# A change to a kernel

A Trainium2 kernel in raw Bass. Each change is traced through the code before it is run; then its result is given, and at the end why.

## The inputs

From the reference program:

~~~python
kernel_name = 'mk_sandwich_d1_jaxref_r8_2d8a92'
~~~

The reference program's inputs, by name, type and shape:

~~~text
L0_attn_x: float32 [2, 1024, 128]
L0_attn_w_in: float32 [384, 128]
L0_attn_kernel_offsets: float32 [16, 16]
L0_attn_kernel_amplitudes: float32 [16, 16]
L0_attn_kernel_sharpness: float32 [16, 16]
L0_ffn_ln1_w: float32 [128]
L0_ffn_ln1_b: float32 [128]
L0_ffn_w_qkv: float32 [128, 384]
L0_ffn_w_proj: float32 [128, 128]
L0_ffn_ln2_w: float32 [128]
L0_ffn_ln2_b: float32 [128]
L0_ffn_gate_w: float32 [128, 8]
L0_ffn_gate_b: float32 [8]
L0_ffn_w1: float32 [8, 128, 512]
L0_ffn_w2: float32 [8, 512, 128]
~~~

## The kernel

This version passes the check below. Parts that the changes do not touch are left out, as marked.

~~~python
import concourse.bass as bass
from concourse import mybir
from contextlib import ExitStack
import numpy as np
def sandwich_kernel(nc, x, w_in, offsets, amplitudes, sharpness, ln1_w, ln1_b, w_qkv, w_proj,
                    ln2_w, ln2_b, gate_w, gate_b, w1, w2, out):
    fp32, bf16 = mybir.dt.float32, mybir.dt.bfloat16
    ALU, ACT, AX = mybir.AluOpType, mybir.ActivationFunctionType, mybir.AxisListType
    B, L, D = x.shape
    P = 128
    T = B * L
    TT = T // P
    H = offsets.shape[0]
    NK = offsets.shape[1]
    DH = D // H
    SCALE = float(np.float32(1.0) / np.sqrt(np.float32(DH)))
    EPS = 1e-5
    E, _, HID = w1.shape
    HC = HID // P
    U = B * H
    QB = L // P
    N = 512
    G = T // N
    TG = N // P
# ... lines 25 to 31 stand in the diff
    SKW = 2 * L - 32
    VM = 32
    NS = (T - E) // P + E
    BODIES = -(-NS // 4)
    LAST = NS - 4 * (BODIES - 1)
    tokens_dram = nc.dram_tensor("tokens", (T, D), fp32, kind="Internal").ap()
# ... lines 38 to 43 stand in the diff
    with ExitStack() as ctx:
        def sb(name, shape, dt=fp32):
            return ctx.enter_context(nc.sbuf_tensor(name, shape, dt))
        def sem(name):
            return ctx.enter_context(nc.semaphore(name))
        x_res = sb("x_res", [P, TT, D])
        y_res = sb("y_res", [P, TT, D])
        norm = sb("norm", [P, TT, D])
        feat = sb("feat", [P, T])
        v_nat = sb("v_nat", [P, TT, D])
        q_rows = sb("q_rows", [P, 2, T], bf16)
        k_rows = sb("k_rows", [P, 2, T], bf16)
        tables = sb("tables", [P, 4096])
        bias_tab = tables[:, 0:2 * TAW].rearrange("p (s c) -> p s c", s=2)
        more_rows = sb("more_rows", [P, 2, 2, T], bf16)
        skew = feat[:, :].bitcast(bf16).rearrange("p (s c) -> p s c", s=2)
        no_use = [y_res[:, n * TG:(n + 1) * TG, :].rearrange("p t d -> p (t d)").bitcast(bf16) for n in range(2)]
# ... lines 61 to 67 stand in the diff
        bias_rest = prob_mem[:, 6144 + N:6144 + 2 * N]
        bias_parts = prob_mem[:, 7168:7168 + 3 * N // 2].bitcast(bf16).rearrange("p (t n) -> p t n", t=3)
        parts = prob_mem[:, 8192:14336].bitcast(bf16).rearrange("p (s t n) -> p s t n", s=2, t=3)
        rest = prob_mem[:, 14336:16384].rearrange("p (r s n) -> p r s n", r=2, s=2)
        WE = 2 * HID
        at = [0]
        def inside(n):
            at[0] += n
            return prob_mem[:, at[0] - n:at[0]]
# ... lines 77 to 84 left out
        o_ring = sb("o_ring", [P, 2, L // 4])
# ... lines 86 to 95 left out
        amp_sel = sb("amp_sel", [P, 2, VM])
        ident = sb("ident", [P, P])
        ident_b = sb("ident_b", [P, P], bf16)
        eps_col = sb("eps_col", [P, 1])
        order = sb("order", [P, E])
        stats = sb("stats", [P, TT, 6])
        meanvar = sb("meanvar", [P, TT, 2])
# ... lines 103 to 109 stand in the diff
        max_parts = sb("max_parts", [P, 2, 3 * QB], bf16)
        max_rows = sb("max_rows", [3 * QB, 2, P], bf16)
        gate = sb("gate", [P, TT, E])
        gate_max = sb("gate_max", [P, TT, 1])
        onehot = sb("onehot", [P, TT + 1, E], bf16)
        before = sb("before", [P, P], bf16)
# ... lines 116 to 140 left out
        expert_u = sb("expert_u", [P, NS], mybir.dt.uint32)
        token_u = sb("token_u", [P, NS], mybir.dt.uint32)
        bank = ctx.enter_context(nc.psum_tensor("bank", [P, 8, N], fp32))
# ... lines 144 to 150 stand in the diff
        bias_loaded = sem("bias_loaded")
        w_in_loaded = sem("w_in_loaded")
        weights_loaded = sem("weights_loaded")
# ... lines 154 to 179 left out
        q_mm = [sem(f"q{a}_mm") for a in range(2)]
        k_mm = [sem(f"k{a}_mm") for a in range(2)]
        v_mm = [sem(f"v{a}_mm") for a in range(2)]
# ... lines 183 to 187 left out
        parts_stored = [sem(f"parts{a}_stored") for a in range(2)]
        first_loaded = [sem(f"first{a}_loaded") for a in range(2)]
        qk_loaded = [[sem(f"qk{a}_loaded{s}") for s in range(4)] for a in range(2)]
# ... lines 191 to 194 left out
        sa_done = [sem(f"sa{a}_done") for a in range(2)]
        max_done = [sem(f"max{a}_done") for a in range(2)]
        sb_done = [sem(f"sb{a}_done") for a in range(2)]
        exp_done = [sem(f"exp{a}_done") for a in range(2)]
# ... lines 199 to 207 stand in the diff
        mrow_stored = [sem(f"mrow{a}_stored") for a in range(2)]
        mrow_loaded = [[sem(f"mrow{a}_loaded{s}") for s in range(2)] for a in range(2)]
        proj_mm = sem("proj_mm")
# ... lines 211 to 235 left out
        past_wait_dve = sem("past_wait_dve")
# ... lines 237 to 242 left out
        def norm_group_out(eng, n, g):
            eng.wait_ge(ln_out_dve, dve_tiles_before(n) + (g + 1) * (TG - ACT_TILES[n]))
            eng.wait_ge(ln_out_act, act_tiles_before(n) + (g + 1) * ACT_TILES[n])
        WARM = 12
        MAX_AT = 2
# ... lines 248 to 250 left out
        def entry(ul, kb, f):
            return ul * EU + 2 * kb + f + (kb > MAX_AT)
        def out_entry(ul):
            return ul * EU + OUT
        def b_bank(n):
            n %= EU * UB
            return SB[n % 3 if n < EU * UB - 1 else 1]
        def bank_user(n):
            m = n - 1
            while b_bank(m) is not b_bank(n):
# ... lines 261 to 277 stand in the diff
        @block.sync
        def _(sp):
            x_tiles = x.rearrange("b (t p) d -> p (b t) d", p=P)
            for g in range(G):
                sp.dma_start(x_res[:, g * TG:(g + 1) * TG, :], x_tiles[:, g * TG:(g + 1) * TG, :]).then_inc(x_loaded[g], 16)
# ... lines 283 to 289 left out
            sp.dma_start(gate_b_sb[:], bass.AP(gate_b.tensor, gate_b.offset, [[0, P], [1, E]])).then_inc(weights_loaded, 16)
            for n, v in enumerate((ln1_w, ln1_b, ln2_w, ln2_b)):
                sp.dma_start(ln_par[:, n:n + 1], v.rearrange("(d o) -> d o", o=1)).then_inc(weights_loaded, 16)
            def store_bias():
                sp.wait_ge(bias_out, 1)
                for c in range(4):
                    sp.dma_start(bias_dram[:, c * N:(c + 1) * N], bias_row[VM * c:VM * c + H, :]).then_inc(bias_stored, 16)
            def store_parts(a, groups):
                for g in groups:
# ... lines 299 to 307 left out
                    if a == 0 and g == 1:
                        sp.wait_ge(bias_stored, 16 * 4)
                        for half in range(2):
                            table_of(sp, 0, 0, half)
                        sp.wait_ge(bias_split, 4)
                        for c in range(4):
                            sp.dma_start(bp_dram[:, :, c * N:(c + 1) * N], bias_parts[VM * c:VM * c + H]).then_inc(bias_parts_stored, 16)
                sp.wait_ge(parts_stored[a], 16 * 4 * (groups[-1] + 1))
            def rows_of(a, h, slot, loaded, which=(0, 1), lo=0, hi=T):
# ... lines 317 to 327 stand in the diff
                store_parts(a, range(G // 2))
                rows_of(a, 0, 0, first_loaded[a], lo=0, hi=L)
                store_parts(a, range(G // 2, G))
                rows_of(a, 0, 0, qk_loaded[a][0], lo=L, hi=T)
# ... lines 332 to 338 left out
            def maxima_of(a, u, ul):
                sp.wait_ge(max_copied[a], u + 1)
                head_slot, b = (ul // B) % 4, ul % B
                sp.dma_start(maxima_dram[ul % 2], max_rows[:, ul % 2, :]).then_inc(mrow_stored[a], 16)
                sp.wait_ge(mrow_stored[a], 16 * (u + 1))
                maxima = maxima_dram[ul % 2].rearrange("(p q) c -> p (q c)", p=3)
# ... lines 345 to 350 stand in the diff
                    for ul in range(UB):
                        u = UB * i + ul
                        hl = ul // B
                        if a == 0 and not (last and hl >= 2):
# ... lines 355 to 362 stand in the diff
                        if first and ul < B:
                            rows_of(a, ul + 2, ul + 2, qk_loaded[a][ul + 2])
                        elif not (last and ul >= B):
                            if ul % B == 0:
                                sp.wait_ge(sb_done[a], 2 * QB * u)
                            rows_of(a, 4 * i + hl + 3, (hl + 3) % 4, qk_loaded[a][(hl + 3) % 4], which=(ul % B,))
                        if a == 1 and first:
                            experts_of(ul)
                body(0, first=True)
# ... lines 372 to 377 stand in the diff
            stage(1)
            token_tiles = tokens_dram.rearrange("(t p) d -> p t d", p=P)
            for g in range(G):
                norm_group_out(sp, 4, g)
                sp.dma_start(token_tiles[:, g * TG:(g + 1) * TG, :], norm[:, g * TG:(g + 1) * TG, :]).then_inc(tokens_stored, 16)
            sp.wait_ge(y_scattered, 16 * NS)
            moe_tiles = moe_dram[0:T].rearrange("(t p) d -> p t d", p=P)
            for g in range(G):
                sp.dma_start(norm[:, g * TG:(g + 1) * TG, :], moe_tiles[:, g * TG:(g + 1) * TG, :]).then_inc(y_loaded[g], 16)
            out_tiles = out.rearrange("b (t p) d -> p (b t) d", p=P)
            for g in range(G):
                sp.wait_ge(out_ready, g + 1)
                sp.dma_start(out_tiles[:, g * TG:(g + 1) * TG, :], norm[:, g * TG:(g + 1) * TG, :]).then_inc(out_stored, 16)
            sp.wait_ge(out_stored, 16 * G)
        @block.gpsimd
        def _(pool):
            steps = [0]
            def chain(ins):
                steps[0] += 1
                ins.then_inc(pool_step, 1)
# ... lines 398 to 401 left out
            chain(nc.gpsimd.affine_select(out=ident[:], in_=ident[:], compare_op=ALU.not_equal, fill=1.0, base=0,
                                          pattern=[[-1, P]], channel_multiplier=1))
            nc.gpsimd.tensor_copy(ident_b[:], ident[:]).then_inc(ident_ready, 1)
            nc.gpsimd.memset(eps_col[:], EPS).then_inc(ident_ready, 1)
            chain(nc.gpsimd.memset(amp_sel[:], 1.0))
            chain(nc.gpsimd.affine_select(out=amp_sel[:], in_=amp_sel[:], compare_op=ALU.is_ge, fill=0.0, base=0,
                                          pattern=[[P, 2], [-NK, VM]], channel_multiplier=1))
            nc.gpsimd.affine_select(out=amp_sel[:], in_=amp_sel[:], compare_op=ALU.is_ge, fill=0.0,
                                    base=NK - 1, pattern=[[-P, 2], [NK, VM]], channel_multiplier=-1).then_inc(mask_ready, 1)
# ... lines 411 to 415 left out
            chain(nc.gpsimd.memset(v_ring[:], 0.0))
            chain(nc.gpsimd.memset(v_ring[:, :, :, DH:DH + 1], 1.0))
            pool.sem_inc(ones_ready, 1)
# ... lines 419 to 425 stand in the diff
            pool.wait_ge(consts_ready, 2)
            chain(nc.gpsimd.memset(onehot[:], 0.0))
            chain(nc.gpsimd.memset(ones_b[:], 1.0))
            chain(nc.gpsimd.affine_select(out=before[:], in_=ones_b[:], compare_op=ALU.is_gt, fill=0.0, base=0,
                                          pattern=[[1, P]], channel_multiplier=-1))
            chain(nc.gpsimd.memset(lower[:], 1.0))
            chain(nc.gpsimd.affine_select(out=lower[:], in_=lower[:], compare_op=ALU.is_gt, fill=0.0, base=0,
                                          pattern=[[1, E], [-1, E]], channel_multiplier=0))
            for dst, pattern, base, per_row in ((tile_start, [[P, NS + 1]], 0, 0), (tile_no, [[1, NS]], 0, 0),
# ... lines 435 to 438 left out
            pool.sem_inc(moe_consts_ready, 1)
            def v_of(a, h, slot, wait):
                if wait:
                    pool.wait_ge(av_done[a], B * (h - 1))
                pool.sem_inc(past_wait_pool, 1)
                nc.gpsimd.tensor_copy(v_ring[:, slot, :, 0:DH],
                                      v_nat[:, :, bass.ds(h * DH, DH)]).then_inc(v_ready[a], 1)
# ... lines 446 to 453 left out
            def split_maxima(a, u, slot):
                pool.wait_ge(max_done[a], QB * (u + 1))
                m, r = unit_max[:, slot, :], max_rest[:, slot]
                hi, mid, lo = (max_parts[:, slot, n * QB:(n + 1) * QB] for n in range(3))
                pool.sem_inc(past_wait_pool, 1)
                nc.gpsimd.tensor_copy(hi, m).then_inc(split_step[a], 1)
                pool.wait_ge(split_step[a], 4 * u + 1)
                nc.gpsimd.tensor_tensor(mid, m, hi, ALU.subtract).then_inc(split_step[a], 1)
# ... lines 462 to 481 left out
            def add_odd_groups(dst, wait, added):
                for g in range(1, G, 2):
                    ts = slice(g * TG, (g + 1) * TG)
# ... lines 485 to 508 left out
        def _(act):
# ... lines 510 to 517 left out
            def projections(a):
                for g in range(G):
# ... lines 520 to 524 left out
                    nc.scalar.copy(parts[:, 1, 0, cols], bank[:, 5 + 2 * (g % 2), :]).then_inc(part_hi[a], 1)
                    act.wait_ge(v_mm[a], g + 1)
                    nc.scalar.copy(v_nat[:, g * TG:(g + 1) * TG, :],
                                   bank[:, g, :].rearrange("p (t d) -> p t d", t=TG)).then_inc(v_evac[a], 1)
                    for s in range(2):
                        act.wait_ge(part_rest[a], 2 * g + s + 1)
                        nc.scalar.copy(parts[:, s, 1, cols], rest[:, g % 2, s, :]).then_inc(part_mid[a], 1)
# ... lines 532 to 536 left out
            norm_part(0, x_res, norm)
            act.wait_ge(w_t_mm, 1)
            nc.scalar.copy(w_in_t[:].rearrange("p c d -> p (c d)"), bank[:, 4, 0:3 * D]).then_inc(w_t_ready, 1)
            act.wait_ge(sharp_ready, 2)
            for t in range(2):
                act.wait_ge(bias_sq, t + 1)
                nc.scalar.activation(bias_e[:, t, :], bias_e[:, t, :], ACT.Exp,
                                     scale=neg_sharp[:, t:t + 1]).then_inc(bias_exp, 1)
# ... lines 545 to 551 stand in the diff
            for half in range(2):
                table_of(act, 1, 1, half)
# ... lines 554 to 573 stand in the diff
                body(U // UB - 1, last=True)
                evacuate(a, U - 1, (U - 1) % 2, True)
            stage(0)
            norm_part(1, norm, norm)
            norm_part(2, x_res, y_res)
            norm_part(3, y_res, norm)
            projections(1)
            stage(1)
            norm_part(4, y_res, norm)
            for g in range(G // 2):
                act.wait_ge(tp_done, 3 * G + g + 1)
                nc.scalar.activation(feat[:, g * N:(g + 1) * N], bank[:, g, :], ACT.Identity, scale=ln_par[:, 2:3],
# ... lines 586 to 600 left out
        def _(dve):
            dve.wait_ge(bias_loaded, 48)
            nc.vector.tensor_scalar(neg_sharp[:], bias_par[:, 2, :], -1.0, None, ALU.mult).then_inc(sharp_ready, 1)
            dve.wait_ge(sharp_ready, 1)
            nc.vector.tensor_tensor(neg_sharp[:], neg_sharp[:], bias_par[:, 2, :], ALU.min).then_inc(sharp_ready, 1)
            def norm_stats(n, src, before=None):
                for t in range(TT):
                    if before and t % TG == 0:
                        before(t // TG)
                    nc.vector.bn_stats(stats[:, t, :], src[:, t, :]).then_inc(ln_stats, 1)
# ... lines 611 to 613 left out
            def norm_apply(n, src, dst, then=None, then_groups=range(G)):
# ... lines 615 to 619 left out
                for g in range(G):
                    for t in range(g * TG, (g + 1) * TG - ACT_TILES[n]):
                        nc.vector.tensor_scalar(dst[:, t, :], src[:, t, :], meanvar[:, t, 0:1], rstd[:, t:t + 1],
                                                ALU.subtract, ALU.mult).then_inc(ln_out_dve, 1)
# ... lines 624 to 630 left out
            for t in range(2):
                ins = nc.vector.tensor_scalar(amp_sel[:, t, :], amp_sel[:, t, :], bias_par[:, 1, t:t + 1], None, ALU.mult)
            ins.then_inc(amp_ready, 1)
            def feature_major(a, par=None, groups=range(G), banks=G, ready=feat_ready):
                for g in groups:
                    dve.wait_ge(tp_done, a * G + g + 1)
                    dst, src = feat[:, g * N:(g + 1) * N], bank[:, g % banks, :]
                    if par is None:
                        nc.vector.tensor_copy(dst, src).then_inc(ready, 1)
                    else:
                        nc.vector.tensor_scalar(dst, src, ln_par[:, par:par + 1], ln_par[:, par + 1:par + 2],
                                                ALU.mult, ALU.add).then_inc(ready, 1)
            def projections(a):
                for g in range(G):
                    cols = slice(g * N, (g + 1) * N)
                    for s in range(2):
# ... lines 647 to 649 left out
                        nc.vector.scalar_tensor_tensor(rest[:, g % 2, s, :], bank[:, 4 + 2 * (g % 2) + s, :], SCALE if s == 0 else 1.0,
                                                       parts[:, s, 0, cols], ALU.mult, ALU.subtract).then_inc(part_rest[a], 1)
# ... lines 652 to 654 left out
                                                ALU.subtract).then_inc(part_lo[a], 1)
                    if a == 0 and g == 0:
                        dve.wait_ge(bias_mm, 1)
# ... lines 658 to 673 stand in the diff
                if a == 0:
                    dve.sem_inc(past_wait_dve, 1)
                    tab = bias_tab[:, head_slot, qb * P + L - 1:qb * P + L]
                    bias = bass.AP(tab.tensor, tab.offset, [list(tab.ap[0]), [-1, L]])
                    nc.vector.tensor_tensor_reduce(out=no_use[qb % 2], in0=scores, in1=bias, scale=1.0, scalar=LEAST, op0=ALU.add,
# ... lines 679 to 689 stand in the diff
                for qb in range(QB):
# ... lines 691 to 698 stand in the diff
                        done = last and ul >= UB - AU
                        if a == 0 and ul % B == 0 and not done:
                            dve.wait_ge(tab_loaded[hl % 2], 32 * (2 * i + hl // 2 + 1))
# ... lines 702 to 723 stand in the diff
            norm_apply(1, norm, norm, add_x, range(0, G, 2))
            norm_stats(2, x_res, lambda g: dve.wait_ge(x_added[g % 2], g // 2 + 1))
            norm_apply(2, x_res, y_res)
            norm_stats(3, y_res, lambda g: norm_group_out(dve, 2, g))
            norm_apply(3, y_res, norm)
            dve.wait_ge(weights_loaded, 16 * 8)
# ... lines 730 to 739 stand in the diff
                nc.vector.tensor_tensor(y_res[:, ts, :], y_res[:, ts, :],
                                        bank[:, 2 + g, :].rearrange("p (t d) -> p t d", t=TG), ALU.add).then_inc(proj_added, 1)
                dve.wait_ge(proj_added, g + 1)
            norm_stats(4, y_res, add_projection)
            norm_apply(4, y_res, norm)
            feature_major(3, 2, range(G // 2, G), ready=gate_feat_ready)
            n = [0]
            def chain(ins):
                n[0] += 1
                ins.then_inc(gate_step, 1)
# ... lines 750 to 837 left out
            def add_experts(g):
                ts = slice(g * TG, (g + 1) * TG)
# ... lines 840 to 848 left out
        def _(pe):
            pe.wait_ge(ident_ready, 1)
            pe.wait_ge(w_in_loaded, 16)
            for c in range(3):
                ins = nc.tensor.transpose(bank[:, 4, c * D:(c + 1) * D], w_in_nat[:, c, :], ident[:])
# ... lines 854 to 857 left out
            def transposes(a, src, wait):
                for g in range(G):
                    wait(g)
                    for tt in range(TG):
                        ins = nc.tensor.transpose(bank[:, g, tt * P:(tt + 1) * P], src[:, g * TG + tt, :], ident[:])
                    ins.then_inc(tp_done, 1)
            def bias_rows():
# ... lines 865 to 867 left out
                for t in range(2):
                    for c in range(4):
                        ins = nc.tensor.matmul(bank[VM * c:VM * (c + 1), 3, :], amp_sel[:, t, :],
                                               bias_e[:, t, c * N:(c + 1) * N],
                                               start=(t == 0), stop=(t == 1), tile_position=(0, VM * c))
                ins.then_inc(bias_mm, 1)
            def projections(a, wq, wk, wv):
                for g in range(G):
# ... lines 876 to 879 left out
                    nc.tensor.matmul(bank[:, 4 + 2 * (g % 2), :], wq, feat[:, cols], start=True, stop=True).then_inc(q_mm[a], 1)
                    if g >= 2:
                        pe.wait_ge(part_rest[a], 2 * g - 2)
                    nc.tensor.matmul(bank[:, 5 + 2 * (g % 2), :], wk, feat[:, cols], start=True, stop=True).then_inc(k_mm[a], 1)
                    if a == 0 and g == G - 1:
                        pe.wait_ge(bias_out, 1)
                    for tt in range(TG):
                        t = g * TG + tt
                        ins = nc.tensor.matmul(bank[:, g, tt * P:(tt + 1) * P], feat[:, t * P:(t + 1) * P], wv,
                                               start=True, stop=True)
                    ins.then_inc(v_mm[a], 1)
                    if a == 0 and g == 1:
                        bias_rows()
# ... lines 893 to 903 stand in the diff
                                        k_ring[head_slot][rows, b * L + f * N:b * L + (f + 1) * N], start=True, stop=True)
            def weigh_v(a, ul, kb, last_inc):
                head_slot, b = (ul // B) % 2, ul % B
# ... lines 907 to 913 stand in the diff
            def before_av(a, i, ul, guard_bank):
                u = 4 * i + ul
                if ul % 2 == 0:
                    pe.wait_ge(v_ready[a], 2 * i + ul // 2 + 1)
                if guard_bank:
                    pe.wait_ge(o_ready[a], u)
            pe.wait_ge(part_rest[0], 2 * G)
            pe.wait_ge(v_evac[0], G)
            def block_a(a, u, ul, qb, guard, halves=(0, 1)):
                if guard:
                    pe.wait_ge(max_done[a], QB * u + qb - 1)
                for f in halves:
                    ins = scores_a(qb % 2, (ul // B) % 4, ul % B, qb, f)
                return ins
            def maxima_t(a, u, slot, dst):
                pe.wait_ge(split_step[a], 4 * u + 4)
                nc.tensor.transpose(dst, max_parts[:, slot, :], ident_b[:]).then_inc(max_t_mm[a], 1)
            def b_bank_free(a, i, n, first, last):
                ul, half = bank_user(n)
                if first and ul < 0:
                    return
# ... lines 935 to 945 stand in the diff
                return nc.tensor.matmul(b_bank(entry(ul, kb, f)), k_ring[ul // B][rows, b * L + kb * P:b * L + (kb + 1) * P],
                                        q_ring[ul // B][rows, b * L + f * N:b * L + (f + 1) * N],
                                        start=True, stop=(a == 1))
            def bias_b(ul, kb, f):
                for c in range(4):
                    at = f * N - kb * P - 32 * c + L - 32
                    ins = nc.tensor.matmul(b_bank(entry(ul, kb, f))[32 * c:32 * (c + 1), :], flip[:], skew[0:96, (ul // B) % 2, at:at + N],
                                           start=False, stop=True, tile_position=(0, 32 * c))
                ins.then_inc(sb_done[0], 1)
            def stage(a):
                for qb in range(QB):
                    if qb == 0:
                        pe.wait_ge(first_loaded[a], 16 * QK_DMAS)
                    block_a(a, 0, 0, qb, qb >= 2).then_inc(sa_done[a], 1)
                pe.wait_ge(qk_loaded[a][0], 16 * QK_DMAS)
                for qb in range(QB):
                    block_a(a, 1, 1, qb, True).then_inc(sa_done[a], 1)
                    if qb == MAX_AT:
                        maxima_t(a, 0, 0, max_t(2))
                if a == 0:
                    pe.wait_ge(flip_ready, 1)
                def body(i, first=False, last=False):
# ... lines 968 to 974 stand in the diff
                        for kb in range(QB):
                            if kb == 0 and lu % B == 0 and not done:
                                pe.wait_ge(qk_loaded[a][(lu // B) % 4], 16 * QK_DMAS * (i + 1 + lu // UB))
                            for f in range(2):
                                b_bank_free(a, i, entry(ul, kb, f), first, last)
                                ins = scores_b(a, ul, kb, f)
                                if a == 1:
                                    ins.then_inc(sb_done[1], 1)
                                if not done:
# ... lines 984 to 997 stand in the diff
                            if kb < 2:
# ... lines 999 to 1020 stand in the diff
            pe.wait_ge(weights_loaded, 16 * 8)
            projections(1, w_qkv_sb[:, 0, :], w_qkv_sb[:, 1, :], w_qkv_sb[:, 2, :])
# ... lines 1023 to 1025 left out
            def output_transposes(groups):
                for g in groups:
                    for tt in range(TG):
                        ins = nc.tensor.transpose(bank[:, g % 2, tt * P:(tt + 1) * P], norm[:, g * TG + tt, :], ident[:])
                    ins.then_inc(tp_done, 1)
            def output_projection(groups):
                for g in groups:
                    pe.wait_ge(feat_ready, 2 * G + g + 1)
                    for tt in range(TG):
                        t = g * TG + tt
# ... lines 1036 to 1049 stand in the diff
            keep_warm(WARM)
            transposes(3, norm, lambda g: norm_group_out(pe, 4, g))
            pe.wait_ge(proj_added, G)
            for t in range(TT):
                g = t // TG
# ... lines 1055 to 1058 left out
                ins = nc.tensor.matmul(bank[:, 7, t * E:(t + 1) * E], feat[:, t * P:(t + 1) * P], gate_w_sb[:], start=True, stop=True)
            ins.then_inc(gate_mm, 1)
# ... lines 1061 to 1063 left out
            for t in range(TT):
                ins = nc.tensor.matmul(out_tiles_e[:, (t + 1) * E:], ones_b[:], spread_ap(onehot[:, t, :], [0, TT - t], [1, E]),
                                       start=False, stop=(t == TT - 1))
            ins.then_inc(rank_mm, 1)
            pe.wait_ge(numbers_ready, 3)
            for t in range(TT):
                ins = nc.tensor.matmul(bank[:, 7, 0:2 * NS], has_place[:, t, :], numbers[:, t].rearrange("p a j -> p (a j)"),
                                       start=(t == 0), stop=(t == TT - 1))
            ins.then_inc(numbers_mm, 1)
            def sorted_rows(i, n):
# ... lines 1074 to 1077 left out
                nc.tensor.transpose(bank[:, n % 2, 0:P], slot_rows[:, n, :], ident[:]).then_inc(slot_t_mm, 1)
            def up(i, n, first):
# ... lines 1080 to 1084 left out
                for c in range(HC):
                    ins = nc.tensor.matmul(bank[:, 2 + n % 2, c * P:(c + 1) * P], w_ring[:, n, c * P:(c + 1) * P],
                                           slot_feat[:, n, :], start=True, stop=True)
                ins.then_inc(up_mm, 1)
            def down(i, n, first):
# ... lines 1090 to 1093 left out
                for c in range(HC):
                    ins = nc.tensor.matmul(bank[:, 4 + n % 2, 0:D], hidden[:, n % 2, c, :],
# ... lines 1096 to 1131 left out
~~~

## The check

Each version is built for the chip and then run in the instruction-level simulator with its race detector on. The run must end, and the outputs must be finite and agree with the reference within bounds. A version can fail by a data race, a semaphore race, a deadlock, NaN or inf, wrong values, a read of memory that it has not written, or a refusal by the build. The simulator fills memory that was never written with NaN and refuses most reads of bytes that still belong to an earlier tile. The race detector takes semaphore waits and drains, with what follows from them, as order. Queue order serves between TensorE's matmuls and transposes, except in the row-tile case below; on another engine it does not order a compute instruction's write after an earlier compute instruction's read, whatever the distance. It also counts as data races, when nothing orders them, two engines on one PSUM bank and 32-partition quadrant, reads included; two matmuls from different row tiles of one tiling mode into one bank and quadrant; and two Pool instructions in which different Q7 cores both read or both write the same 16 partitions, the cores being counted from each operand's start partition. A wait on an engine's compute instruction covers its earlier compute instructions. Most reads of SBUF or PSUM bytes last written under another tensor's name are refused, padding included.

## Change 1, to the kernel above

~~~diff
--- before.py
+++ after.py
@@ -25,7 +25,8 @@
     LEAST = -3.0e38
     PAIRS = H // 2
     KR = 7 * DH
-    QK_DMAS = 8
+    QK_DMAS = 10
+    SUM_LOADS = 5 + 2 * 4
     HP = P // 2
     UB = 8
     TAW = 2 * L - P
@@ -38,6 +39,7 @@
     moe_dram = nc.dram_tensor("moe_out", (T + NS * P, D), fp32, kind="Internal").ap()
     qp_dram = [nc.dram_tensor(f"q_parts{a}", (H, DH, 3, T), bf16, kind="Internal").ap() for a in range(2)]
     kp_dram = [nc.dram_tensor(f"k_parts{a}", (H, 3, DH, T), bf16, kind="Internal").ap() for a in range(2)]
+    o_dram = nc.dram_tensor("unit_sums", (U, P, L // 4), fp32, kind="Internal").ap()
     maxima_dram = nc.dram_tensor("maxima_rows", (2, 3 * QB, P), bf16, kind="Internal").ap()
     bias_dram = nc.dram_tensor("bias_rows", (H, 2 * L), fp32, kind="Internal").ap()
     bp_dram = nc.dram_tensor("bias_parts", (H, 3, 2 * L), bf16, kind="Internal").ap()
@@ -61,7 +63,9 @@
         q_ring = [q_rows[:, 0], q_rows[:, 1], more_rows[:, 0, 0], more_rows[:, 0, 1]]
         k_ring = [k_rows[:, 0], k_rows[:, 1], more_rows[:, 1, 0], more_rows[:, 1, 1]]
         prob_mem = sb("prob_mem", [P, 2 * QB * L])
-        prob = prob_mem[:, :].rearrange("p (s k q) -> p s k q", s=2, k=QB)
+        prob = prob_mem[:, 0:QB * L].rearrange("p (k q) -> p k q", k=QB)
+        o_all = prob_mem[:, QB * L:QB * L + T]
+        den_all = prob_mem[0:H, QB * L + T:QB * L + 2 * T]
         bias_e = prob_mem[:, 0:4096].rearrange("p (t n) -> p t n", t=2)
         rel_pos = prob_mem[:, 4096:6144]
         bias_row = prob_mem[:, 6144:6144 + N]
@@ -103,7 +107,7 @@
         std = sb("std", [P, TT])
         rstd = sb("rstd", [P, TT])
         shift_by = sb("shift_by", [P, TT])
-        recip = sb("recip", [P, 2, 4, 2])
+        recip = sb("recip", [P, 2, TG, H])
         flip = sb("flip", [96, 32], bf16)
         unit_max = sb("unit_max", [P, 2, QB])
         max_rest = sb("max_rest", [P, 2, QB])
@@ -144,7 +148,6 @@
         SA = [bank[:, 0:2, :], bank[:, 2:4, :]]
         SB = [bank[:, 4 + n, :] for n in range(3)]
         AV = bank[:, 7, 0:L // 4]
-        LAST_OUT = bank[:, 4, 0:2 * P]
         def spread_ap(ap, *dims):
             return bass.AP(ap.tensor, ap.offset, [list(ap.ap[0])] + [list(d) for d in dims])
         x_loaded = [sem(f"x_loaded{g}") for g in range(G)]
@@ -199,9 +202,11 @@
         v_ready = [sem(f"v{a}_ready") for a in range(2)]
         av_done = [sem(f"av{a}_done") for a in range(2)]
         o_ready = [sem(f"o{a}_ready") for a in range(2)]
-        unit_t_mm = [sem(f"unit{a}_t_mm") for a in range(2)]
-        unit_recip = [sem(f"unit{a}_recip") for a in range(2)]
-        unit_scaled = [sem(f"unit{a}_scaled") for a in range(2)]
+        o_stored = [sem(f"o{a}_stored") for a in range(2)]
+        o_loaded = [[sem(f"o{a}_loaded{b}") for b in range(2)] for a in range(2)]
+        natural_mm = [sem(f"natural{a}_mm") for a in range(2)]
+        natural_recip = [sem(f"natural{a}_recip") for a in range(2)]
+        natural_done = [sem(f"natural{a}_done") for a in range(2)]
         split_step = [sem(f"split{a}_step") for a in range(2)]
         max_t_mm = [sem(f"max{a}_t_mm") for a in range(2)]
         max_copied = [sem(f"max{a}_copied") for a in range(2)]
@@ -261,17 +266,15 @@
                 m -= 1
             ul, r = m // EU, m % EU
             return ul, (None if r == OUT else r - (r > OUT))
-        def out_of(n):
-            return b_bank(n)[:, 0:2 * P]
         def max_t(n):
-            return b_bank(n)[0:3 * QB, 2 * P:2 * P + P // 2].bitcast(bf16)
+            return b_bank(n)[0:3 * QB, 0:P // 2].bitcast(bf16)
         def table_of(queue, h, slot, half):
             row = bias_dram[bass.ds(h, 1), half * HP:half * HP + TAW]
             src = bass.AP(row.tensor, row.offset, [[1, HP], [1, TAW]])
             queue.dma_start(bias_tab[half * HP:(half + 1) * HP, slot, :], src).then_inc(tab_loaded[slot], 16)
         def skew_of(queue, h, slot):
             row = bp_dram[bass.ds(h, 1), 0, 0:SKW]
-            src = bass.AP(row.tensor, row.offset, [[2 * L, 3], [1, 32], [1, SKW]])
+            src = bass.AP(row.tensor, row.offset, [[1, 32], [2 * L, 3], [1, SKW]])
             queue.dma_start(skew[0:96, slot, 0:SKW], src).then_inc(skew_loaded[slot], 16)
         ctx.enter_context(nc.allow_non_contiguous_dma(reason="head rows and skewed tables"))
         block = ctx.enter_context(nc.Block())
@@ -317,11 +320,15 @@
                 for s in which:
                     ring = (q_ring, k_ring)[s][slot]
                     one = (qp_dram, kp_dram)[s][a][bass.ds(h, 1), 0, 0, lo:hi]
-                    pairs = ([[0, 2], [T, 3 * DH]], [[T, 2 * DH], [0, 3]])[s]
                     last = (qp_dram[a][bass.ds(h, 1), :, 0, lo:hi], kp_dram[a][bass.ds(h, 1), 2, :, lo:hi])[s]
                     for f in range(2):
-                        sp.dma_start(ring[f * HP:f * HP + 6 * DH, lo:hi],
-                                     bass.AP(one.tensor, one.offset, pairs + [[1, hi - lo]])).then_inc(loaded, 16)
+                        if s == 0:
+                            for r in range(2):
+                                sp.dma_start(ring[f * HP + 3 * DH * r:f * HP + 3 * DH * (r + 1), lo:hi],
+                                             bass.AP(one.tensor, one.offset, [[T, 3 * DH], [1, hi - lo]])).then_inc(loaded, 16)
+                        else:
+                            sp.dma_start(ring[f * HP:f * HP + 6 * DH, lo:hi],
+                                         bass.AP(one.tensor, one.offset, [[T, 2 * DH], [0, 3], [1, hi - lo]])).then_inc(loaded, 16)
                         sp.dma_start(ring[f * HP + 6 * DH:f * HP + KR, lo:hi],
                                      last.rearrange("o d n -> (o d) n")).then_inc(loaded, 16)
             def first_rows(a):
@@ -345,6 +352,24 @@
                 for f in range(2):
                     sp.dma_start(q_ring[head_slot][f * HP + KR:f * HP + KR + 3, b * L + f * N:b * L + (f + 1) * N],
                                  maxima[:, f * N:(f + 1) * N]).then_inc(mrow_loaded[a][ul % 2], 16)
+            def store_sums(a, u, slot):
+                sp.wait_ge(o_ready[a], u + 1)
+                sp.dma_start(o_dram[bass.ds(u, 1)].rearrange("o p w -> (o p) w"), o_ring[:, slot, :]).then_inc(o_stored[a], 16)
+            def load_sums(a, b, first, heads):
+                sp.wait_ge(o_stored[a], 16 * (B * (first + heads - 1) + b + 1))
+                W = L // 4
+                unit = o_dram[B * first + b]
+                if heads == 1:
+                    sp.dma_start(o_all[first * DH:(first + 1) * DH, b * L:(b + 1) * L],
+                                 bass.AP(unit.tensor, unit.offset, [[W, DH], [VM * W, 4], [1, W]])).then_inc(o_loaded[a][b], 16)
+                else:
+                    for c in range(4):
+                        sp.dma_start(o_all[first * DH:(first + heads) * DH, b * L + c * W:b * L + (c + 1) * W],
+                                     bass.AP(unit.tensor, unit.offset + VM * W * c,
+                                             [[B * P * W, heads], [W, DH], [1, W]])).then_inc(o_loaded[a][b], 16)
+                sp.dma_start(den_all[first:first + heads, b * L:(b + 1) * L],
+                             bass.AP(unit.tensor, unit.offset + DH * W,
+                                     [[B * P * W, heads], [VM * W, 4], [1, W]])).then_inc(o_loaded[a][b], 16)
             def stage(a):
                 maxima_of(a, 0, 0)
                 def body(i, first=False, last=False):
@@ -355,8 +380,14 @@
                             if ul % B == 0:
                                 sp.wait_ge(max_done[0], QB * (u + B))
                             table_of(sp, 4 * i + hl + 2, hl % 2, ul % B)
+                        if not (first and ul == 0):
+                            store_sums(a, u - 1, (ul - 1) % B)
                         if not (last and ul == UB - 1):
                             maxima_of(a, u + 1, ul + 1)
+                        if last and ul in (2, 3):
+                            load_sums(a, ul - 2, 0, H - UB // B)
+                        if last and ul >= 2:
+                            load_sums(a, ul % B, (u - 2) // B, 1)
                         if a == 0 and ul % B == 0 and not (first and ul == 0) and not (last and hl == 3):
                             sp.wait_ge(sb_done[0], 2 * QB * u)
                             skew_of(sp, 4 * i + hl + 1, (hl + 1) % 2)
@@ -372,6 +403,9 @@
                 with sp.Fori(1, U // UB - 1) as i:
                     body(i)
                 body(U // UB - 1, last=True)
+                load_sums(a, 0, H - 1, 1)
+                store_sums(a, U - 1, 1)
+                load_sums(a, 1, H - 1, 1)
             stage(0)
             first_rows(1)
             rows_of(1, 1, 1, qk_loaded[1][1])
@@ -419,7 +453,7 @@
             chain(nc.gpsimd.memset(flip[:], 0.0))
             for n in range(3):
                 chain(nc.gpsimd.affine_select(out=flip[:], in_=flip[:], compare_op=ALU.not_equal, fill=1.0,
-                                              base=-31 - 32 * n, pattern=[[1, 32]], channel_multiplier=1))
+                                              base=-93 - n, pattern=[[3, 32]], channel_multiplier=1))
             pool.sem_inc(flip_ready, 1)
             nc.gpsimd.iota(order[:], [[-1, E]], base=E, channel_multiplier=0,
                            allow_small_or_imprecise_dtypes=True).then_inc(consts_ready, 1)
@@ -545,7 +579,7 @@
             def evacuate(a, u, slot, wait):
                 act.wait_ge(av_done[a], u + 1)
                 if wait:
-                    act.wait_ge(unit_t_mm[a], u - 1)
+                    act.wait_ge(o_stored[a], 16 * (u - 1))
                 nc.scalar.copy(o_ring[:, slot, :], AV).then_inc(o_ready[a], 1)
             projections(0)
             act.wait_ge(bias_stored, 16 * 4)
@@ -554,20 +588,26 @@
             act.wait_ge(bias_parts_stored, 16 * 4)
             for h in range(2):
                 skew_of(act, h, h)
+            def maxima_out(a, u, slot, src, stored):
+                act.wait_ge(max_t_mm[a], u + 1)
+                if stored:
+                    act.wait_ge(mrow_stored[a], 16 * (u - 1))
+                nc.scalar.copy(max_rows[:, slot, :], src).then_inc(max_copied[a], 1)
             def stage(a):
+                maxima_out(a, 0, 0, max_t(2), False)
                 def body(i, first=False, last=False):
                     for ul in range(UB):
                         u = UB * i + ul
-                        if not (first and ul < 2):
-                            act.wait_ge(av_done[a], u - 1)
                         for kb in range(QB):
                             if kb == 2 and not (first and ul < 1):
                                 evacuate(a, u - 1, (ul - 1) % 2, not (first and ul < 3))
                             for half in range(2):
                                 act.wait_ge(sb_done[a], 2 * (QB * u + kb) + half + 1)
-                                nc.scalar.activation(prob[:, ul % 2, kb, half * N:(half + 1) * N],
+                                nc.scalar.activation(prob[:, kb, half * N:(half + 1) * N],
                                                      b_bank(entry(ul, kb, half)),
                                                      ACT.Exp).then_inc(exp_done[a], 1)
+                            if kb == MAX_AT and not (last and ul == UB - 1):
+                                maxima_out(a, u + 1, (ul + 1) % 2, max_t(out_entry(ul)), not (first and ul == 0))
                 body(0, first=True)
                 with act.Fori(1, U // UB - 1) as i:
                     body(i)
@@ -658,16 +698,15 @@
                         nc.vector.tensor_copy(bias_row, bank[:, 3, :]).then_inc(bias_out, 1)
             feature_major(0)
             projections(0)
-            def scale_unit(a, u, h, b, slot, out):
-                out_t = out.rearrange("p (s c m) -> p c s m", s=2, c=4)
-                dve.wait_ge(unit_t_mm[a], u + 1)
-                dve.sem_inc(past_wait_dve, 1)
-                nc.vector.reciprocal(recip[:, slot], out_t[:, :, :, DH]).then_inc(unit_recip[a], 1)
-                dve.wait_ge(unit_recip[a], u + 1)
-                dve.sem_inc(past_wait_dve, 1)
-                nc.vector.tensor_tensor(norm[:, b * QB:(b + 1) * QB, bass.ds(h * DH, DH)].rearrange("p (c s) j -> p c s j", s=2),
-                                        out_t[:, :, :, 0:DH], spread_ap(recip[:, slot], [2, 4], [1, 2], [0, DH]),
-                                        ALU.mult).then_inc(unit_scaled[a], 1)
+            def natural(a, g):
+                ts = slice(g * TG, (g + 1) * TG)
+                dve.wait_ge(natural_mm[a], g + 1)
+                nc.vector.reciprocal(recip[:, g % 2], bank[:, 4 + g % 2, 0:TG * H].rearrange("p (t h) -> p t h", t=TG)
+                                     ).then_inc(natural_recip[a], 1)
+                dve.wait_ge(natural_recip[a], g + 1)
+                nc.vector.tensor_tensor(norm[:, ts, :].rearrange("p t (h d) -> p (t h) d", h=H),
+                                        bank[:, g % 2, :].rearrange("p (t h d) -> p (t h) d", t=TG, h=H),
+                                        spread_ap(recip[:, g % 2], [1, TG * H], [0, DH]), ALU.mult).then_inc(natural_done[a], 1)
             def block_max(a, u, qb, slot, head_slot):
                 dve.wait_ge(sa_done[a], QB * u + qb + 1)
                 scores = SA[qb % 2].rearrange("p a n -> p (a n)")
@@ -679,11 +718,6 @@
                                                    op1=ALU.max, accum_out=unit_max[:, slot, qb:qb + 1]).then_inc(max_done[0], 1)
                 else:
                     nc.vector.tensor_reduce(unit_max[:, slot, qb:qb + 1], scores, AX.X, ALU.max).then_inc(max_done[1], 1)
-            def maxima_out(a, u, slot, src, stored):
-                dve.wait_ge(max_t_mm[a], u + 1)
-                if stored:
-                    dve.wait_ge(mrow_stored[a], 16 * (u - 1))
-                nc.vector.tensor_copy(max_rows[:, slot, :], src).then_inc(max_copied[a], 1)
             def stage(a):
                 if a == 0:
                     dve.wait_ge(tab_loaded[0], 32)
@@ -691,8 +725,6 @@
                     block_max(a, 0, qb, 0, 0)
                 for qb in range(QB):
                     block_max(a, 1, qb, 1, 0)
-                    if qb == MAX_AT:
-                        maxima_out(a, 0, 0, max_t(2), False)
                 def body(i, first=False, last=False):
                     for ul in range(UB):
                         u, hl = UB * i + ul, (ul + AU) // B
@@ -702,22 +734,14 @@
                         for qb in range(QB):
                             if not done:
                                 block_max(a, u + AU, qb, ul % 2, hl % 2)
-                            if qb == MAX_AT:
-                                if not (last and ul == UB - 1):
-                                    maxima_out(a, u + 1, (ul + 1) % 2, max_t(out_entry(ul)), not (first and ul == 0))
-                                if not (first and ul < 2):
-                                    scale_unit(a, u - 2, 4 * i + (ul - 2) // 2, ul % 2, ul % 2, out_of(out_entry(ul)))
-                    if last:
-                        scale_unit(a, U - 2, H - 1, 0, 0, SA[0][:, 0, 0:2 * P])
                 body(0, first=True)
                 with dve.Fori(1, U // UB - 1) as i:
                     body(i)
                 body(U // UB - 1, last=True)
             stage(0)
             def last_units(g):
-                if g == G // 2:
-                    scale_unit(0, U - 1, H - 1, 1, 1, LAST_OUT)
-                dve.wait_ge(unit_scaled[0], U - 1 if g < G // 2 else U)
+                natural(0, g)
+                dve.wait_ge(natural_done[0], g + 1)
             norm_stats(1, norm, last_units)
             def add_x(g, ts):
                 nc.vector.tensor_tensor(x_res[:, ts, :], x_res[:, ts, :], norm[:, ts, :], ALU.add).then_inc(x_added[0], 1)
@@ -730,10 +754,13 @@
             feature_major(1, 0)
             projections(1)
             stage(1)
+            for g in range(G // 2):
+                natural(1, g)
             feature_major(2, None, range(G // 2), 2)
             def add_projection(g):
                 if g == G // 2:
-                    scale_unit(1, U - 1, H - 1, 1, 1, LAST_OUT)
+                    for late in range(G // 2, G):
+                        natural(1, late)
                     feature_major(2, None, range(G // 2, G), 2)
                 ts = slice(g * TG, (g + 1) * TG)
                 dve.wait_ge(proj_mm, g + 1)
@@ -893,11 +920,17 @@
             transposes(0, norm, lambda g: norm_group_out(pe, 0, g))
             pe.wait_ge(w_t_ready, 1)
             projections(0, w_in_t[:, 2, :], w_in_t[:, 0, :], w_in_t[:, 1, :])
-            def to_natural(a, u, slot, out):
-                pe.wait_ge(o_ready[a], u + 1)
-                for half in range(2):
-                    ins = nc.tensor.transpose(out[:, half * P:(half + 1) * P], o_ring[:, slot, half * P:(half + 1) * P], ident[:])
-                ins.then_inc(unit_t_mm[a], 1)
+            def to_natural(a, g):
+                pe.wait_ge(o_loaded[a][g // (G // B)], 16 * SUM_LOADS)
+                if g >= 2:
+                    pe.wait_ge(natural_done[a], g - 1)
+                for tt in range(TG):
+                    t = g * TG + tt
+                    nc.tensor.transpose(bank[:, 4 + g % 2, tt * H:(tt + 1) * H], den_all[:, t * P:(t + 1) * P], ident[0:H, 0:H])
+                for tt in range(TG):
+                    t = g * TG + tt
+                    ins = nc.tensor.transpose(bank[:, g % 2, tt * P:(tt + 1) * P], o_all[:, t * P:(t + 1) * P], ident[:])
+                ins.then_inc(natural_mm[a], 1)
             def scores_a(slot, head_slot, b, qb, f):
                 rows = slice(f * HP, f * HP + KR)
                 return nc.tensor.matmul(SA[slot][:, f, :], q_ring[head_slot][rows, b * L + qb * P:b * L + (qb + 1) * P],
@@ -907,7 +940,7 @@
                 W = L // 4
                 for c in range(4):
                     ins = nc.tensor.matmul(AV[VM * c:VM * (c + 1), :], v_ring[:, head_slot, b * QB + kb, :],
-                                           prob[:, ul % 2, kb, c * W:(c + 1) * W], start=(kb == 0), stop=(kb == QB - 1),
+                                           prob[:, kb, c * W:(c + 1) * W], start=(kb == 0), stop=(kb == QB - 1),
                                            tile_position=(0, VM * c))
                 if last_inc:
                     ins.then_inc(av_done[a], 1)
@@ -935,11 +968,8 @@
                 u = UB * i + ul
                 if half is not None:
                     pe.wait_ge(exp_done[a], 2 * QB * u + half + 1)
-                else:
-                    if not (last and ul == UB - 1):
-                        pe.wait_ge(max_copied[a], u + 2)
-                    if not (first and ul < 2):
-                        pe.wait_ge(unit_scaled[a], u - 1)
+                elif not (last and ul == UB - 1):
+                    pe.wait_ge(max_copied[a], u + 2)
             def scores_b(a, ul, kb, f):
                 rows = slice(f * HP, f * HP + KR + 3)
                 b = ul % B
@@ -968,7 +998,7 @@
                     for ul in range(UB):
                         u, lu = UB * i + ul, ul + AU
                         done = last and lu >= UB
-                        no_max, no_out = last and ul == UB - 1, first and ul < 2
+                        no_max = last and ul == UB - 1
                         pe.wait_ge(mrow_loaded[a][ul % 2], 32 * (4 * i + ul // 2 + 1))
                         if a == 0 and ul % B == 0:
                             pe.wait_ge(skew_loaded[(ul // B) % 2], 16 * (2 * i + ul // (2 * B) + 1))
@@ -984,14 +1014,6 @@
                                     ins = block_a(a, u + AU, lu, kb, f == 0, (1 - f,))
                             if not done:
                                 ins.then_inc(sa_done[a], 1)
-                            if kb == MAX_AT:
-                                b_bank_free(a, i, out_entry(ul), first, last)
-                                if not no_out:
-                                    to_natural(a, u - 2, ul % 2, out_of(out_entry(ul)))
-                                if not no_max:
-                                    maxima_t(a, u + 1, (ul + 1) % 2, max_t(out_entry(ul)))
-                            if last and ul == UB - 1 and kb == QB - 2:
-                                to_natural(a, u - 1, (ul - 1) % 2, SA[0][:, 0, 0:2 * P])
                             if a == 0:
                                 for f in range(2):
                                     bias_b(ul, kb, f)
@@ -999,22 +1021,27 @@
                                 if not (first and ul == 0):
                                     pe.wait_ge(exp_done[a], 2 * (QB * (u - 1) + kb + 6) + 2)
                                     weigh_v(a, (ul - 1) % UB, kb + 6, kb == 1)
-                            elif kb > 2:
-                                if kb == 3:
+                            else:
+                                if kb == 2:
                                     before_av(a, UB // 4 * i, ul, not (first and ul == 0))
                                 pe.wait_ge(exp_done[a], 2 * (QB * u + kb - 2) + 2)
-                                for late in range(0 if kb == 3 else kb - 2, kb - 1):
-                                    weigh_v(a, ul, late, False)
+                                weigh_v(a, ul, kb - 2, False)
+                            if kb == MAX_AT and not no_max:
+                                b_bank_free(a, i, out_entry(ul), first, last)
+                                maxima_t(a, u + 1, (ul + 1) % 2, max_t(out_entry(ul)))
                 body(0, first=True)
                 with pe.Fori(1, U // UB - 1) as i:
                     body(i)
                 body(U // UB - 1, last=True)
             stage(0)
             pe.wait_ge(exp_done[0], 2 * QB * U)
+            for g in range(G // 2):
+                to_natural(0, g)
             for kb in (6, 7):
                 weigh_v(0, 3, kb, kb == 7)
-            to_natural(0, U - 1, 1, LAST_OUT)
-            pe.wait_ge(unit_scaled[0], U)
+            for g in range(G // 2, G):
+                to_natural(0, g)
+            pe.wait_ge(natural_done[0], G)
             norm_group_out(pe, 2, G - 1)
             keep_warm(WARM)
             transposes(1, norm, lambda g: norm_group_out(pe, 3, g))
@@ -1036,14 +1063,17 @@
                         ins = nc.tensor.matmul(bank[:, 2 + g, tt * P:(tt + 1) * P], feat[:, t * P:(t + 1) * P], w_proj_sb[:],
                                                start=True, stop=True)
                     ins.then_inc(proj_mm, 1)
-            pe.wait_ge(unit_scaled[1], U - 1)
-            output_transposes(range(G // 2))
             pe.wait_ge(exp_done[1], 2 * QB * U)
+            for g in range(G // 2):
+                to_natural(1, g)
             for kb in (6, 7):
                 weigh_v(1, 3, kb, kb == 7)
+            pe.wait_ge(natural_done[1], G // 2)
+            output_transposes(range(G // 2))
             output_projection(range(G // 2))
-            to_natural(1, U - 1, 1, LAST_OUT)
-            pe.wait_ge(unit_scaled[1], U)
+            for g in range(G // 2, G):
+                to_natural(1, g)
+            pe.wait_ge(natural_done[1], G)
             output_transposes(range(G // 2, G))
             output_projection(range(G // 2, G))
             pe.wait_ge(ln_stats, 5 * TT)
~~~

### Trace

1. Hunks in order.
- `QK_DMAS` goes 8→10; `SUM_LOADS` = 13 is new.
- `o_dram` is new. `prob` shrinks to one slot; `o_all` and `den_all` sit in the freed half of `prob_mem`.
- `recip` grows and `LAST_OUT` goes. `o_stored[a]`, `o_loaded[a][b]` and the `natural_*` semaphores replace the `unit_*` ones.
- `max_t` moves to column 0. `skew_of` and `flip` change row order. The q load in `rows_of` is split.
- SP gains `store_sums` and `load_sums`. ACT takes over `maxima_out`, loses its `av_done` wait before the exps, and now waits on `o_stored` in `evacuate`.
- DVE's `scale_unit` becomes `natural`. PE's `to_natural` works per group, and `weigh_v` uses the single `prob`.

2. Sizes. The names imply B=2, L=1024, T=2048, QB=8, G=4, UB=8, with D=128 from the square transposes. The lines for `AU` and `EU` are left out; the prologue fits AU=2. H=16 and DH=8 fit KR=56 and `HP`=64. U=32, so there are four bodies. `recip` grows from 64 to 512 bytes a partition; no space total can be formed.

3. Do the row loads count to 10? Per f, q issues two 24-row loads and one tail, and k issues one and a tail: (3+2)·2 = 10. Destinations 24r..24r+24 cover the 48 rows. All waits use `16 * QK_DMAS`. The count agrees.

4. Skew order. Source `[[1, 32], [2 * L, 3], [1, SKW]]` puts shift j, part t on partition 3j+t. `base=-93 - n` with pattern `[[3, 32]]` gives a one where p = 3(31−m)+n. So column m sums the three parts of shift 31−m, as before. The values stay right.

5. Is single-slot `prob` overwritten early? ACT writes `prob[:, kb]` for u after `sb_done` reaches 2(8u+kb)+half+1. `weigh_v` of u−1 at kb<6 is issued in the previous unit at kb+2; kb 6 and 7 are issued in unit u at kb 0 and 1, before scores 6 and 7. The later PE increment covers those reads, so the dropped `av_done` wait is not needed.

6. AV, bank 7. PE's kb=2 runs `before_av`, waiting for `o_ready` ≥ u. ACT evacuates u−1 at its kb=2, after `av_done` reaches u at PE's kb=1. ACT gets there needing only exps 0 and 1 of u. No cycle appears.

7. Maxima on ACT. PE's `maxima_t` for u+1 comes at kb=2, after `weigh_v(ul, 0)`, which needs exp kb=0; ACT waits for `max_t_mm` after exp kb=2. PE reuses the bank after `max_copied` ≥ u+2. The prologue copy of unit 0 feeds `mrow_loaded`, which PE waits for before body 0. `mrow_stored` has one store in flight, since SP waits for 16(u+1) each time. This closes.

8. `load_sums` contents. Row h·8+j of `o_all` receives partition 32c+j of unit 2h+b, and the denominators come from row 32c+8, the ones column. Heads 0..11 take 4+1 loads; heads 12..15 take 2 each, giving 13 per b. For b=0 they are issued at ul=2, 4, 6 and at the end; for b=1 at ul=3, 5, 7 and at the end. PE waits for 16·13, the whole count.

9. Is `o_all` live against `parts`? Its columns 8192..12287 lie in the `parts` area; `store_parts` waited for all its stores before the stage. The expert lines using `inside` are left out, so nothing is concluded about them.

10. Natural conversion. `to_natural` g=0,1 writes banks 0, 1, 4, 5 after every exp; the last `maxima_t` waited for the split of unit 31, which waited for all of `max_done`. So the score readers are finished. g=2,3 wait for `natural_done` 1 and 2. The den transpose has 16 input rows and a 16×16 identity, legal. `natural` reads one PSUM tensor per instruction. In stage 1 the reciprocal of g=2 reuses slot 0; `natural_recip` ≥ 2 came after the multiply of g=0 on DVE, so that is ordered. The output transposes wait for `natural_done`, and `output_projection` waits for `feat_ready` before banks 0 and 1 return.

11. End of stage. SP: `load_sums(a, 0, H - 1, 1)` waits for 31 stores, all issued. PE then transposes b=0, weighs kb 6 and 7 of unit 31, ACT evacuates, SP stores and loads b=1. No circular wait.

12. `o_stored[a]` is one semaphore for every store of a stage. `store_sums` issues `.then_inc(o_stored[a], 16)` and SP does not wait for it before the next store. ACT: `act.wait_ge(o_stored[a], 16 * (u - 1))`. Can two stores be in flight when this wait is evaluated?
- Evacuating unit 2 waits for 16, meant for store 0 (slot 0). Store 0 is issued in SP's trip ul=1 after `o_ready` ≥ 1, store 1 in trip ul=2 after `o_ready` ≥ 2.
- Evacuation of unit 1 has no store wait (`not (first and ul < 3)`), so nothing puts completion of store 0 before issue of store 1.
- SP's trip 2 also precedes the maxima load that lets PE begin unit 3, where unit 2 is evacuated. So store 1 is always issued by then, and both may be outstanding.

13. Does the shared queue order them? The Trainium skill's DMA page says completion is not FIFO per issuing engine, and that with two DMAs in flight on one semaphore a threshold can be filled by the later one's engines before the earlier has landed. The value 16 can therefore come from parts of stores 0 and 1. ACT would then rewrite slot 0 while store 0 reads it.

14. Middle trip: evacuating unit 10 waits for 144; stores 0..7 are known complete from the wait of unit 9 (128), while stores 8 and 9 are both possible. The same ambiguity recurs every trip. `load_sums` at u=26 waits for 16·25 with 26 stores issued, so stores 24 and 25 can both meet it and unit 24 may be read early. Several other DMA streams are split by slot or group, such as `mrow_loaded[a][ul % 2]`, `qk_loaded[a][s]` and `x_loaded[g]`; this one is not.

15. Weighing. The arithmetic, counts, banks and progress close on the printed lines. The fault met first is the wait on `o_stored[0]` for unit 2, which increments of store 0 or store 1 can satisfy; the data race on `o_ring` follows from it. A simulator that completed same-queue DMAs strictly in order would let it through, which leaves some chance of a pass. The forecast is a semaphore race.

Verdict before the run: it fails with a semaphore race (chance of passing: 32 in 100).

### Result

The version failed with a semaphore race.

~~~text
SemaphoreRace: Activation (I-2392) waits for semaphore $181 o0_stored >= 16, which can be met by SP (I-162) (incremented it to 16) and also by SP (I-181) (incremented it to 32): on hardware the wait may pass after either.
~~~

## Trying a fix

Steps 12 to 14 found it: `$181 o0_stored >= 16` is the wait of `evacuate` for unit 2, I-162 is store 0 and I-181 store 1. One repair is a semaphore per `o_ring` slot, with `load_sums` recounted on slot `b` as well.

~~~diff
--- before.py
+++ after.py
@@ -203,5 +203,5 @@
         av_done = [sem(f"av{a}_done") for a in range(2)]
         o_ready = [sem(f"o{a}_ready") for a in range(2)]
-        o_stored = [sem(f"o{a}_stored") for a in range(2)]
+        o_stored = [[sem(f"o{a}_stored{s}") for s in range(2)] for a in range(2)]
         o_loaded = [[sem(f"o{a}_loaded{b}") for b in range(2)] for a in range(2)]
         natural_mm = [sem(f"natural{a}_mm") for a in range(2)]
@@ -355,7 +355,7 @@
             def store_sums(a, u, slot):
                 sp.wait_ge(o_ready[a], u + 1)
-                sp.dma_start(o_dram[bass.ds(u, 1)].rearrange("o p w -> (o p) w"), o_ring[:, slot, :]).then_inc(o_stored[a], 16)
+                sp.dma_start(o_dram[bass.ds(u, 1)].rearrange("o p w -> (o p) w"), o_ring[:, slot, :]).then_inc(o_stored[a][slot], 16)
             def load_sums(a, b, first, heads):
-                sp.wait_ge(o_stored[a], 16 * (B * (first + heads - 1) + b + 1))
+                sp.wait_ge(o_stored[a][b], 16 * (first + heads))
                 W = L // 4
                 unit = o_dram[B * first + b]
@@ -580,5 +580,5 @@
                 act.wait_ge(av_done[a], u + 1)
                 if wait:
-                    act.wait_ge(o_stored[a], 16 * (u - 1))
+                    act.wait_ge(o_stored[a][slot], 8 * (u - slot))
                 nc.scalar.copy(o_ring[:, slot, :], AV).then_inc(o_ready[a], 1)
             projections(0)
~~~

Evacuating unit u needs its slot's stores through u-2: 16·(u-slot)/2, hence `8 * (u - slot)`. Store u is issued only after that wait, through `o_ready`, so one store per slot is in flight. `load_sums` needs `first + heads` stores of slot `b`; store 24 follows the counted store 22. Two more semaphores are used. The main risk is a fault hidden behind this one, such as a left-out writer in `prob_mem` or the semaphore total. Chance of passing: 81 in 100.

The patched version passed the check.

The run confirms that two counted semaphores, one per `o_ring` slot, leave no race that the detector finds and keep the values within bounds; the patched version was not run on a chip. The feared hidden writer in `prob_mem` and semaphore shortage did not show. The patch cures the fault, and two stores may still overlap. It gives up nothing of the change except two more semaphores. No run tested the `load_sums` line alone, and the printed code has no wait on `o_stored` other than the two that the patch changes.

## Why change 1 failed

The deciding rule, from the message and the Trainium skill's DMA page, is that while two DMAs in flight share a semaphore, a wait for less than their whole count does not show which of them has finished. In the kernel before the change `evacuate` waited on `unit_t_mm[a]`, which transposes on PE raised in program order, and no DMA read `o_ring`. The page reports stale data from such a wait on trn2, so results on a chip could be wrong too.

The trace in hindsight. The forecast was right, by the true cause. Steps 12 and 13 decided it: store 0 and store 1 both outstanding at the wait for 16.

Three false steps:
- Step 9, "Its columns 8192..12287" of `o_all`: it spans 8192..10239; `den_all` takes 10240..12287.
- Step 12, "SP does not wait for it before the next store": true of the trips of all four bodies, since the waits of `load_sums` in the last are at least one store short of those issued; but after the last body `load_sums(a, 0, H - 1, 1)` waits for all 31 stores before store 31 is issued.
- Step 14, "stores 0..7 are known complete from the wait of unit 9 (128)": store 8 is issued by then, so its increments can fill 128 as well.

Step 9 left `inside` open and step 2 inferred `AU`. The second fault, the ambiguous `load_sums` wait, is gone from the patched version: the twelve-head load counts twelve stores of its slot, and a thirteenth is issued only after a wait of `evacuate` has counted those twelve. The result settles step 15's doubt about in-order completion.

To carry over. When a change puts several DMAs on one semaphore, check at each wait on it, whether for reusing a slot or for reading what was stored, which DMAs may be outstanding. If one that the wait does not count is ordered neither after the wait nor after the increments that it counts, it can supply the count, and the wait does not show that the counted ones have finished.
